# Final aggregation on the tensor engine: stationary operands of the set transposes and count matmuls taken 128 columns wide

A Trainium2 kernel in raw Bass, reviewed for correctness before it was run.

## The reference

~~~python
import numpy as np
import jax
import jax.numpy as jnp
def _softmax(x, axis=-1):
    return jax.nn.softmax(x, axis=axis)
def _gelu(x):
    return jax.nn.gelu(x, approximate=True)
def _silu(x):
    return jax.nn.silu(x)
def _sigmoid(x):
    return jax.nn.sigmoid(x)
def _layernorm(x, axis=-1, eps=1e-05):
    m = jnp.mean(x, axis=axis, keepdims=True)
    v = jnp.var(x, axis=axis, keepdims=True)
    return (x - m) / jnp.sqrt(v + eps)
def _scatter_add(tgt, idx, src, axis=0):
    return tgt.at[idx].add(src)
def _segment_sum(src, seg, n):
    return jax.ops.segment_sum(src, seg, n)
kernel_name = 'mk_gnn_resnorm_d2_gnn_r8_2f79fb'
def setup_inputs(seed: int=0):
    np.random.seed(seed)
    _w = jnp.asarray
    def _rec_inputs():
        import jax
        import jax.numpy as jnp
        _gk = jax.random.key(seed)
        x = -0.0001006 + 1 * jax.random.normal(jax.random.fold_in(_gk, 1), (6250, 96), jnp.float32)
        _s = jax.random.randint(jax.random.fold_in(_gk, 2), (50000,), 0, 6250, jnp.int32)
        _d = jax.random.randint(jax.random.fold_in(_gk, 3), (50000,), 0, 6250, jnp.int32)
        _loop = jnp.arange(6250, dtype=jnp.int32)
        src = jnp.concatenate([_s, _d, _loop])
        dst = jnp.concatenate([_d, _s, _loop])
        _o = jnp.argsort(dst, stable=True)
        src = src[_o]
        dst = dst[_o]
        edge_attr_96 = -4.21973e-06 + 0.0999841 * jax.random.normal(jax.random.fold_in(_gk, 12), (106250, 96), jnp.float32)
        return (x, src, dst, edge_attr_96)
    x, src, dst, edge_attr_96 = _rec_inputs()
    def _L0_gnn_setup():
        import jax, jax.numpy as jnp
        import numpy as np
        N_NODES = 6250
        N_EDGES = 100000
        HID = 96
        def _gelu(x):
            return jax.nn.gelu(x, approximate=False)
        key = jax.random.key(seed)
        ks = jax.random.split(key, 12)
        s = 1.0 / np.sqrt(HID)
        return {'x_feat': jax.random.normal(ks[0], (N_NODES, HID), jnp.float32), 'bases': jax.random.normal(ks[1], (N_EDGES, HID), jnp.float32) * 0.1, 'W_pre': jax.random.normal(ks[2], (HID, HID), jnp.float32) * s, 'b_pre': jax.random.normal(ks[3], (HID,), jnp.float32) * s, 'W1': jax.random.normal(ks[4], (HID, HID), jnp.float32) * s, 'b1': jax.random.normal(ks[5], (HID,), jnp.float32) * s, 'W2': jax.random.normal(ks[6], (HID, HID), jnp.float32) * s, 'b2': jax.random.normal(ks[7], (HID,), jnp.float32) * s, 'src': jax.random.randint(ks[8], (N_EDGES,), 0, N_NODES, jnp.int32), 'dst': jax.random.randint(ks[9], (N_EDGES,), 0, N_NODES, jnp.int32)}
    _L0_gnn_all = _L0_gnn_setup()
    _L0_gnn_in = {k: v for k, v in _L0_gnn_all.items() if k in ('W_pre', 'b_pre', 'W1', 'b1', 'W2', 'b2')}
    del _L0_gnn_all
    def _L1_gnn_setup():
        import jax, jax.numpy as jnp
        import numpy as np
        N_NODES = 6250
        N_EDGES = 100000
        D_IN = 96
        D_OUT = 96
        key = jax.random.key(seed)
        k1, k2, k3, k4, k5, k6 = jax.random.split(key, 6)
        x = jax.random.normal(k1, (N_NODES, D_IN), dtype=jnp.float32)
        edge_index = jax.random.randint(k2, (2, N_EDGES), 0, N_NODES, dtype=jnp.int32)
        W_lin = jax.random.normal(k3, (D_OUT, D_IN), dtype=jnp.float32) * 0.1
        b_lin = jax.random.normal(k4, (D_OUT,), dtype=jnp.float32) * 0.1
        W_root = jax.random.normal(k5, (D_OUT, D_IN), dtype=jnp.float32) * 0.1
        b_root = jax.random.normal(k6, (D_OUT,), dtype=jnp.float32) * 0.1
        return {'x': x, 'edge_index': edge_index, 'W_lin': W_lin, 'b_lin': b_lin, 'W_root': W_root, 'b_root': b_root}
    _L1_gnn_all = _L1_gnn_setup()
    _L1_gnn_in = {k: v for k, v in _L1_gnn_all.items() if k in ('W_lin', 'b_lin', 'W_root', 'b_root')}
    del _L1_gnn_all
    return {'x': x, 'src': src, 'dst': dst, 'edge_attr_96': edge_attr_96, 'L0_gnn_W_pre': _L0_gnn_in['W_pre'], 'L0_gnn_b_pre': _L0_gnn_in['b_pre'], 'L0_gnn_W1': _L0_gnn_in['W1'], 'L0_gnn_b1': _L0_gnn_in['b1'], 'L0_gnn_W2': _L0_gnn_in['W2'], 'L0_gnn_b2': _L0_gnn_in['b2'], 'L1_gnn_W_lin': _L1_gnn_in['W_lin'], 'L1_gnn_b_lin': _L1_gnn_in['b_lin'], 'L1_gnn_W_root': _L1_gnn_in['W_root'], 'L1_gnn_b_root': _L1_gnn_in['b_root']}
def reference(x, src, dst, edge_attr_96, L0_gnn_W_pre, L0_gnn_b_pre, L0_gnn_W1, L0_gnn_b1, L0_gnn_W2, L0_gnn_b2, L1_gnn_W_lin, L1_gnn_b_lin, L1_gnn_W_root, L1_gnn_b_root):
    import jax
    import jax.numpy as jnp
    def _L0_gnn_ref(x_feat, bases, W_pre, b_pre, W1, b1, W2, b2, src, dst):
        import jax, jax.numpy as jnp
        import numpy as np
        N_NODES = 6250
        N_EDGES = 100000
        HID = 96
        def _gelu(x):
            return jax.nn.gelu(x, approximate=False)
        n = x_feat.shape[0]
        h = _gelu(x_feat @ W_pre + b_pre)
        msg = h[src] * bases
        aggr = jax.ops.segment_sum(msg, dst, num_segments=n)
        x = x_feat + aggr
        y = _gelu(_gelu(x @ W1 + b1) @ W2 + b2)
        return x + y
    def _L1_gnn_ref(x, edge_index, W_lin, b_lin, W_root, b_root):
        import jax, jax.numpy as jnp
        import numpy as np
        N_NODES = 6250
        N_EDGES = 100000
        D_IN = 96
        D_OUT = 96
        src, dst = (edge_index[0], edge_index[1])
        n = x.shape[0]
        deg = jax.ops.segment_sum(jnp.ones(src.shape[0], dtype=x.dtype), dst, num_segments=n)
        dinv = jax.lax.rsqrt(jnp.maximum(deg, 1.0))
        norm = dinv[src] * dinv[dst]
        h = x @ W_lin.T + b_lin
        msgs = h[src] * norm[:, None]
        agg = jax.ops.segment_sum(msgs, dst, num_segments=n)
        out = agg + x @ W_root.T + b_root
        return jax.nn.relu(out)
    edge_index = jnp.stack([src, dst])
    x = _layernorm(x + _L0_gnn_ref(x, edge_attr_96, L0_gnn_W_pre, L0_gnn_b_pre, L0_gnn_W1, L0_gnn_b1, L0_gnn_W2, L0_gnn_b2, src, dst), axis=-1)
    x = _layernorm(x + _L1_gnn_ref(x, edge_index, L1_gnn_W_lin, L1_gnn_b_lin, L1_gnn_W_root, L1_gnn_b_root), axis=-1)
    return x
_drawn_inputs = setup_inputs
def setup_inputs(seed=0):
    import zlib
    import numpy as np
    out = dict(_drawn_inputs(seed))
    spreads = {}
    factors = {'L0_gnn_b_pre': 3.805}
    for name, (base, spread) in spreads.items():
        noise = np.random.default_rng([zlib.crc32(name.encode()), seed]).standard_normal(out[name].shape)
        drawn = base * np.exp(spread * noise) if base else spread * noise
        out[name] = jnp.asarray(drawn.astype(out[name].dtype))
    for name, factor in factors.items():
        out[name] = (out[name] * factor).astype(out[name].dtype)
    return out
~~~

## The kernel before

This version passed the check below.

Parts that the change does not touch are left out, as marked.

~~~python
from contextlib import ExitStack
import concourse.bass as bass
from concourse import mybir
F32 = mybir.dt.float32
BF16 = mybir.dt.bfloat16
I32 = mybir.dt.int32
ALU = mybir.AluOpType
ACT = mybir.ActivationFunctionType
AX = mybir.AxisListType
P = 128
N_NODES, D = 6250, 96
N_EDGES = 106250
EPS = 1e-5
UT = 5
GU = 3
BODY_TILES = N_EDGES // P
REM = N_EDGES - BODY_TILES * P
UNITS = BODY_TILES // UT
TAILS = [P] * (BODY_TILES - UNITS * UT) + [REM]
ALL_UNITS = UNITS + 1
COLS = BODY_TILES + 1
WIDE = 52
GROUPS = WIDE + UNITS - WIDE * GU
GT = GU * UT
WIDE_COLS = WIDE * GT
LAST_COL = (UNITS - 1) * UT
WIN = 128
NARROW = 64
WINDOWS = -(-N_NODES // WIN)
GS, ES, MS = 8, 4, 5
EARLY = 8
EARLY_TILES = EARLY * UT
CT = 4
CN = CT * P
NT = -(-N_NODES // P)
NP = NT * P
REST = N_NODES - (NT - 1) * P
WHOLE = tuple(range(0, NT, CT)) + (NT,)
FINE = (0,) + tuple(range(3, NT - 5, CT)) + (NT - 4, NT - 2, NT)
CHUNKS = len(WHOLE) - 1
CUTS = len(FINE) - 1
BATCHES = -(-EARLY_TILES // CT)
XT_AT = (0, 1, 4, 8, CHUNKS)
PHASES = (16, 8)
RATE, RATE_LAST = 1.25, (1.5, 2, 3, 3, 5, 8)
TWO_FROM = 8
LATER = 1
ZS = 5
BY_VECTOR = 2
WD = 5
NW = N_NODES // WD
PAIRS = NW // 2
PK = -(-PAIRS // P)
WK = 2 * PK
KC = NT * WD
BP = 4
BUILDS = -(-PAIRS // BP)
GW = 25
GD = GW * WD
STORES = N_NODES // GD
DN = 2 * GD
SPANS = N_NODES // DN
PS = 8
SPLIT = 12
UPPER = N_NODES - SPLIT * DN
META_AT = 7
BUILD_AT = 9
BUILD_STEP = 0.65
CREDIT = (11.0, 14.0)
LEAST = ((124, 8), (ALL_UNITS - 12, 4), (ALL_UNITS, 2))
SETS = (0, 5, 10, 15, 20, 25, 30, 35, 40, 45, 48, 50)
FINALS = len(SETS) - 1
ROWS = (slice(0, GD // 16 * 16), slice(GD // 16 * 16, GD))
EAGER = 5
EAGER_SPANS = SETS[EAGER] // 2
LOADED = (0, 1, 2, 3, 7, 4, 5, 6)
LOAD_AT, LOAD_STEP = 116, 4
# ... lines 78 to 101 left out
def span_chunk(e):
    return next(c for c in range(CUTS) if FINE[c + 1] * P >= span_end(e))
def phases_of(c):
    return [p for p in range(PHASES[0]) if c < TWO_FROM or p not in (3, 14, 15)]
def schedule():
    order, pieces, runs = [], [], []
    added = [min(last_unit(g) + LATER, ALL_UNITS) for g in range(GROUPS)]
    steps = {u: [] for u in range(ALL_UNITS)}
    at = 0
    for c in range(CUTS - 1):
        at = max(at, added[needed(c) - 1] + 1)
        rate = RATE if c < CUTS - 7 else RATE_LAST[c - (CUTS - 7)]
        phases = phases_of(c)
        for i, p in enumerate(phases):
            steps[min(at + int(i / rate), UNITS)].append((p, c))
        at = at + int((len(phases) - 1) / rate) + 1
    known, summed, apart = 0, [0] * SPANS, [None] * SPANS
    stored = [ALL_UNITS] * STORES
# ... lines 120 to 123 left out
    def begin(e):
# ... lines 125 to 127 left out
        apart[e] = len(runs) if is_apart else None
        runs.append([e, None, is_apart, takes])
        return [(e, c, len(runs) - 1, c == summed[e], c == to - 1) for c in range(summed[e], to)]
    def emit_piece(u):
        e, c, r, first, last = open_run.pop(0)
        order.append(("piece", len(pieces)))
        pieces.append((e, c, r, first, last))
        runs[r][1] = len(pieces) - 1
        summed[e] = c + 1
        if last:
            waiting.append((u, r))
    def pick(u, least):
        best, most = None, least - 1
        for e in range(SPANS):
            ready = span_chunk(e) < known or e >= SPLIT
            if ready and stored[2 * e + 1] + 4 <= u:
                gain = FINE[upto(e)] - FINE[summed[e]]
                if gain > most:
                    best, most = e, gain
        return best
    def flush(u):
        while waiting and waiting[0][0] < u:
            order.append(("dense", waiting.pop(0)[1]))
    def next_piece(u, least):
        if not open_run:
            e = pick(u, least)
            if e is not None:
                while len(waiting) > 2:
                    order.append(("dense", waiting.pop(0)[1]))
                open_run.extend(begin(e))
        if open_run:
            emit_piece(min(u, UNITS))
    for u in range(ALL_UNITS):
        order.append(("unit", u))
        if u >= ALL_UNITS - GS:
            order.append(("back", u - (ALL_UNITS - GS)))
        if u == META_AT:
            order.append(("meta", 0))
        order += [("add", g) for g in range(GROUPS) if added[g] == u]
        flush(u)
        order += [("store", k) for k in range(STORES) if stored[k] == u]
        if u >= LOAD_AT and (u - LOAD_AT) % LOAD_STEP == 0 and (u - LOAD_AT) // LOAD_STEP < len(LOADED):
            order.append(("load", LOADED[(u - LOAD_AT) // LOAD_STEP]))
        credit += CREDIT[u > built]
        pairs = []
        for j in range(BUILDS):
            if BUILD_AT + int(j * BUILD_STEP) == u:
                order.append(("build", j))
                pairs += range(j * BP, min(j * BP + BP, PAIRS))
        slots = max(len(pairs), 2 * CT)
        for i in range(slots):
            for k, (p, c) in enumerate(steps[u]):
                if k * slots // len(steps[u]) == i:
                    order.append(("step0", p, c))
                    if p == phases_of(c)[-1]:
                        known = c + 1
            if i < len(pairs):
                order.append(("pair", pairs[i]))
                for k in range(STORES):
                    if last_pair_of(k) == pairs[i]:
# ... lines 188 to 204 left out
    for p in phases_of(CUTS - 1):
        order.append(("step0", p, CUTS - 1))
        order.extend(("step1",) + step for step in behind.get(p, ()))
    done = [x[2] for x in order if x[0:2] == ("step1", 1)]
# ... lines 209 to 220 left out
def build(nc, x, xT_in, src, dst, first, tile_first, tile_rows, edge, edge_tail, W_pre, b_pre, W1, b1, W2, b2,
          WlinT, b_lin, WrootT, b_root, out):
    with ExitStack() as ctx:
        def sb(name, shape, dt=F32):
            return ctx.enter_context(nc.sbuf_tensor(name, shape, dt))
        def sem(name):
            return ctx.enter_context(nc.semaphore(name))
        def sems(name):
            return [sem(name + "_r0"), sem(name + "_r1")]
        table = [nc.dram_tensor("table_h", (NP, D), F32).ap(),
                 nc.dram_tensor("table_t", (NP, D), F32).ap()]
        x2_hbm = nc.dram_tensor("x2_hbm", (NP, D), F32).ap()
        counts_hbm = nc.dram_tensor("counts_hbm", (STORES, P, NT * GD), BF16).ap()
        early_late = sb("early_late", [P, NT * 3 * D // 2])
        xT = early_late[0:D + 1, 0:NP]
        parts = early_late[:].bitcast(BF16).rearrange("p (a q d) -> p a q d", q=3, d=D)
        counts_raw = sb("counts_raw", [P, 2 * NT * GD // 2])
        counts = counts_raw[:].bitcast(BF16).rearrange("p (s a n) -> p s a n", s=2, n=GD)
        below = counts_raw[:, 0:WK * COLS // 2].bitcast(BF16)
# ... lines 240 to 243 left out
        piece = piece_raw[:].bitcast(BF16).rearrange("p (s h n) -> p s h n", s=PS, h=2)
        hots_raw = sb("hots_raw", [P, 2 * BP * (P + KC)])
        hots = hots_raw[:].bitcast(BF16).rearrange("p (s n) -> p s n", s=2)
        def hot_b(j):
            return hots[:, j % 2, 0:BP * P * 2].rearrange("p (i b w) -> p i b w", i=BP, w=2)
        def hot_k(j):
            return hots[:, j % 2, BP * P * 2:].rearrange("p (i k w) -> p i k w", i=BP, w=2)
        def scratch(raw, q, dt=F32):
            return raw[:, q * WK * P:(q + 1) * WK * P].bitcast(dt).rearrange("p (k e) -> p k e", e=P)
        sel, step_d, step_s = (scratch(piece_raw, q) for q in range(3))
        more_d, more_s, next_d, next_s = (scratch(hots_raw, q // 2)[:, q % 2 * PK:(q % 2 + 1) * PK] for q in range(4))
        is_next = counts_raw[:, PK * 6 * P:PK * 7 * P].rearrange("p (k e) -> p k e", e=P)
        src_i, blk_i = scratch(piece_raw, 0, I32), scratch(piece_raw, 2, I32)
        src_b, src_bf = scratch(hots_raw, 0, I32), scratch(hots_raw, 1)
        valid, key = scratch(piece_raw, 0), scratch(piece_raw, 2)
        sumT = sb("sumT", [D + 1, NP + WIN])
        kb = sb("kb", [P, 2 * WK * P], BF16)
        srcs = sb("srcs", [P, COLS], I32)
        dsts = sb("dsts", [P, COLS], I32)
        base = sb("base", [P, GROUPS], I32)
        rel = sb("rel", [P, COLS])
        taken = sb("taken", [P, GROUPS])
        ident = sb("ident", [P, P])
        iota = sb("iota", [P, 256])
        thr = sb("thr", [P, WK])
        tiles_below = sb("tiles_below", [P, PK])
        widx = sb("widx", [P, PK], I32)
        win_start = sb("win_start", [P, WINDOWS])
        w_pre = sb("w_pre", [D + 1, D])
        w1 = sb("w1", [D, D])
        b1c = sb("b1c", [D, 1])
        w2 = sb("w2", [D + 1, D])
        w_lin = sb("w_lin", [D + 1, D])
        w_root = sb("w_root", [D + 1, D])
        gath = sb("gath", [P, GS * UT, D])
        edg = sb("edg", [P, ES, UT, D])
        msg = sb("msg", [P, MS, UT, D + 1])
        onehot = sb("onehot", [P, MS, UT, WIN])
        rooms = {c: room for room, sets in ((counts_raw[:], (0, 1, 2, 3, 7)), (hots_raw[:], (4, 5, 6)),
                                            (edg[:].rearrange("p s j d -> p (s j d)"), (8, 9, 10)))
                 for c in sets}
        taken_up = {}
        last_counts = []
        for c in range(FINALS):
            tiles = 2 * tiles_of_cut(CUTS - 1) if c < EAGER else tiles_of_cut(CUTS - 1)
            words = (SETS[c + 1] - SETS[c]) * tiles * GD // 2
            at = taken_up.get(id(rooms[c]), 0)
            taken_up[id(rooms[c])] = at + words
            last_counts.append(rooms[c][:, at:at + words].bitcast(BF16).rearrange("p (h n) -> p h n", n=tiles * GD))
        colsT = sb("colsT", [D + 1, CN])
        xTc = sb("xTc", [D + 1, CN])
        xc = sb("xc", [P, CT, D])
        y1 = sb("y1", [D + 1, CN])
        y2 = sb("y2", [P, CT, D])
        x2T = sb("x2T", [D + 1, CN])
        xr = sb("xr", [P, CT, D + 1])
        stage = sb("stage", [P, ZS * UT * D])
        h_out = stage[:, 0:4 * CT * D].rearrange("p (s n) -> p s n", s=4)
        z = stage[:].rearrange("p (s t d) -> p s t d", s=ZS, d=D)
        bns = sb("bns", [P, ZS, UT, 6])
        mean = sb("mean", [P, ZS, UT])
        gap = sb("gap", [P, ZS, UT])
        gap_sq = sb("gap_sq", [P, ZS, UT])
        spread = sb("spread", [P, ZS, UT])
        inv = sb("inv", [P, ZS, UT])
        shift = sb("shift", [P, ZS, UT])
        degs = sb("degs", [P, CT])
        by_degs = sb("by_degs", [P, CT])
        by_spread = sb("by_spread", [P, CT])
        eps_degs = sb("eps_degs", [P, ZS, UT])
        slot_idx = sb("slot_idx", [P, UT], I32)
        dst_f = sb("dst_f", [P, UT])
        extent = sb("extent", [P, 8])
        worst = sb("worst", [1, 4])
        flag = sb("flag", [1, 1], I32)
        def bank(name, shape):
            return ctx.enter_context(nc.psum_tensor(name, shape, F32))
        seg = [bank(f"seg{q}", [P, 512]) for q in range(2)]
        bank_a, bank_b = (bank(f"bank_{q}", [P, 512]) for q in "ab")
        bank_q = [bank(f"bank_q{q}", [P, 512]) for q in range(3)]
        counters = bank("counters", [P, 512])
        iota_ps = counters[:, 0:WIN]
        iota_b = counters[:, WIN:WIN + P].bitcast(BF16).rearrange("p (b w) -> p b w", w=2)
        iota_k = counters[:, WIN + P:WIN + P + KC].bitcast(BF16).rearrange("p (k w) -> p k w", w=2)
        s_pad = sem("s_pad")
        s_ones = sem("s_ones")
        s_init = sem("s_init")
        s_twice = sem("s_twice")
        s_identz = sem("s_identz")
        s_const = sem("s_const")
        s_zero = sem("s_zero")
        s_base = sem("s_base")
        s_xT = [sem(f"s_xT{q}") for q in range(4)]
        s_wpre = sem("s_wpre")
# ... lines 338 to 393 left out
        s_x2 = sem("s_x2")
        s_x2t = sem("s_x2t")
        s_x2T = sem("s_x2T")
        s_tmm = sem("s_tmm")
        s_rmm = sem("s_rmm")
        s_t = sem("s_t")
        s_t1 = sem("s_t1")
        s_parts = sem("s_parts")
        s_xr = sem("s_xr")
        s_shipped = sem("s_shipped")
        s_back = [sem(f"s_back{s}") for s in range(GS)]
        s_aggn = sem("s_aggn")
        s_f = sem("s_f")
        s_shift = sem("s_shift")
        s_y = sem("s_y")
        s_y_rest = sem("s_y_rest")
        s_out = [sem(f"s_out{s}") for s in range(ZS)]
        s_stat = sems("s_stat")
        s_mean = sems("s_mean")
        s_sum = sem("s_sum")
        s_mean_v = sem("s_mean_v")
        s_var = sems("s_var")
        s_sqrt = sems("s_sqrt")
        s_inv = sems("s_inv")
        order, pieces, runs, apart = schedule()
        def before(item, *of):
            return sum(1 for x in order[:order.index(item)] if x[0:len(of)] == of)
        def added_before(item):
            return before(item, "add")
        def rooted_before(item):
            return sum(1 for x in order[:order.index(item)] if x[0] == "step0" and x[1] == phases_of(x[2])[-1])
        last_pair = order.index(("pair", PAIRS - 1))
        one_bank = sum(1 for r in range(len(runs)) if any(
            x[2] == r and order.index(("piece", q)) < last_pair for q, x in enumerate(pieces)))
        def bank_of(r):
            return 2 if r < one_bank else (r - one_bank) % 3
        def sums(r):
            return bank_q[bank_of(r)]
        def run_before(r):
            return max((v for v in range(r) if bank_of(v) == bank_of(r)), default=None)
        def set_nodes(c):
            return slice(SETS[c] * GD, SETS[c + 1] * GD)
        def chunks_of(c):
            return sum(1 for f in range(CUTS) if FINE[f] * P < set_nodes(c).stop)
        def is_apart(k):
            return apart[k // 2] is not None
        def tiles_in(c, cuts=FINE):
            return cuts[c + 1] - cuts[c]
        def again_0(step):
            for c in range(CUTS):
                for p in phases_of(c):
                    step(p, CUTS + c, c)
        def again_1(step):
            for c in range(FINALS):
                for p in range(PHASES[1]):
                    step(p, FINALS + c, c)
        def out_before(n, c):
            each = 16 * len(ROWS)
            return each * (n // FINALS * len(range(c % ZS, FINALS, ZS)) + c // ZS)
        def back_count(n, c):
            return 16 * (n // FINALS * len(range(c % GS, FINALS, GS)) + c // GS + 1)
        def x_count(n):
            return 32 * (n + 1) + 16 * ((n + 1) // CUTS)
        def nodes_of(c, cuts=FINE):
            return slice(cuts[c] * P, cuts[c + 1] * P)
        def tiles_of(c, cuts=FINE):
            return slice(cuts[c], cuts[c + 1])
        def flat(a):
            return a.rearrange("p t d -> p (t d)")
        def rows_of(tab, c, cuts=FINE):
            return tab[nodes_of(c, cuts), :].rearrange("(t p) d -> p t d", p=P)
        def by_tile(bank, tiles, d=D):
            return bank[:, 0:tiles * d].rearrange("p (t d) -> p t d", d=d)
        def place_of(c):
            return (ALL_UNITS + c) % GS
        def back(c):
            return gath[0:GD, place_of(c) * UT:place_of(c) * UT + tiles_in(c, SETS)]
        def by_rows(tab, c):
            return tab[set_nodes(c), :].rearrange("(t p) d -> p t d", p=GD)
        def by_vector(c):
            return c >= FINALS - BY_VECTOR
        def of_its_kind(n, c):
            return n // FINALS * BY_VECTOR + c - (FINALS - BY_VECTOR) if by_vector(c) else \
                n // FINALS * (FINALS - BY_VECTOR) + c
        def set_bank(c):
            return (bank_q[0], bank_q[1], bank_q[2], seg[0], seg[1], bank_a, bank_b)[c % 7]
        def turned_set(c):
            return set_bank(c)[0:GD, 0:tiles_in(c, SETS) * (D + 1)].rearrange("p (t d) -> p t d", d=D + 1)
        def per_node(v, tiles):
            return v.unsqueeze(2).to_broadcast([P, tiles, D])
        def gathers_before(u):
            return sum(16 * len(sizes(v)) for v in range(EARLY, u + 1) if v % GS == u % GS)
        def edges_landed(u):
            return sum(16 * (1 if v < UNITS else len(TAILS)) for v in range(u + 1) if v % ES == u % ES)
        def batch(b):
            return range(b * CT, min((b + 1) * CT, EARLY_TILES))
# ... lines 490 to 505 left out
        def _(sp):
# ... lines 507 to 511 left out
            sp.dma_start(dsts[:, 0:COLS - 1], dst[0]).then_inc(s_dst, 16)
            sp.dma_start(base[:], first.partition_broadcast(P)).then_inc(s_dst, 16)
            sp.dma_start(dsts[0:REM, COLS - 1:COLS], dst[1]).then_inc(s_dst, 16)
            sp.dma_start(srcs[:, EARLY_TILES:COLS - 1], src[0][:, EARLY_TILES:]).then_inc(s_src, 16)
# ... lines 516 to 525 left out
            def load_x(n, c):
                if n > 0:
                    sp.wait_ge(s_zx, n)
                whole = tiles_in(c) - (c == CUTS - 1)
                sp.dma_start(xc[:, 0:whole], x[FINE[c] * P:(FINE[c] + whole) * P, :].rearrange("(t p) d -> p t d", p=P)
                             ).then_inc(s_xc, 16)
                cols = min(tiles_in(c) * P, N_NODES - FINE[c] * P)
                sp.dma_start(xTc[0:D, 0:cols], xT_in[:, FINE[c] * P:FINE[c] * P + cols]).then_inc(s_xc, 16)
                if c == CUTS - 1:
                    sp.dma_start(xc[0:REST, whole], x[N_NODES - REST:N_NODES, :]).then_inc(s_xc, 16)
# ... lines 536 to 553 left out
            def load_piece(q):
# ... lines 555 to 557 left out
                if q >= PS:
                    sp.wait_ge(s_used, q - PS + 1)
                cols = slice(FINE[c] * GD, FINE[c + 1] * GD)
                sp.dma_start(piece[:, q % PS, :, 0:tiles_in(c) * GD],
                             counts_hbm[2 * e:2 * e + 2, :, cols].rearrange("h b n -> b h n")
                             ).then_inc(s_piece[q % PS], 16)
            def load_last(c):
# ... lines 565 to 571 left out
                else:
                    sp.wait_ge(s_msg, ALL_UNITS)
                cols = slice(FINE[CUTS - 2 if c < EAGER else CUTS - 1] * GD, NT * GD)
                sp.dma_start(last_counts[c], counts_hbm[SETS[c]:SETS[c + 1], :, cols].rearrange("h b n -> b h n")
                             ).then_inc(s_load[c], 16)
            def load_back(n, c):
                sp.wait_ge(s_xr, 16 * (n // FINALS * CUTS + chunks_of(c)))
                if c >= GS:
                    sp.wait_ge(s_f, n - GS + 1)
# ... lines 581 to 649 left out
        def _(pool):
            pool.iota(iota[:], [[1, 256]], base=0, channel_multiplier=0,
                      allow_small_or_imprecise_dtypes=True)
            pool.iota(thr[:].rearrange("p (k w) -> p k w", w=2), [[2 * P * WD, PK], [WD, 2]], base=0,
                      channel_multiplier=2 * WD, allow_small_or_imprecise_dtypes=True)
            pool.memset(ident[:], 0.0).then_inc(s_identz, 1)
            pool.wait_ge(s_identz, 1)
            pool.affine_select(out=ident[:], in_=ident[:], compare_op=ALU.not_equal, fill=1.0, base=0,
# ... lines 658 to 825 left out
        def general_dve(dve, r, rows):
            if r == 0:
                dve.memset(sumT[:], 0.0).then_inc(s_cleared, 1)
                dve.wait_ge(s_cleared, 1)
                dve.wait_ge(s_const, 2)
# ... lines 831 to 867 left out
        def node_stage_0(dve, p, n, c):
# ... lines 869 to 932 left out
            if p == phases_of(c)[-1]:
                dve.wait_ge(s_rmm, n + 1)
                dve.wait_ge(s_x1, n + 1)
                if n < CUTS:
                    dve.wait_ge(s_add, added_before(("step0", p, c)))
                dve.tensor_copy(sumT[0:D, nodes_of(c)], second_bank(c)[0:D, 0:tiles * P]).then_inc(s_base, 1)
        def node_stage_1(dve, p, n, c):
            s, tiles = c % ZS, tiles_in(c, SETS)
# ... lines 941 to 983 left out
        def _(dve):
# ... lines 985 to 1011 left out
            for c in range(CUTS):
                if taken_at[c + 1] > taken_at[c]:
                    dve.memset(taken[:, taken_at[c]:taken_at[c + 1]], float(P * FINE[c]))
            dve.memset(sumT[:], 0.0).then_inc(s_zero, 1)
            dve.wait_ge(s_dst, 3 * 16)
            dve.memset(rel[:], 0.0).then_inc(s_rel, 1)
# ... lines 1018 to 1075 left out
            def add(g):
# ... lines 1077 to 1084 left out
                if rooted_before(("add", g)) > 0:
                    dve.wait_ge(s_base, rooted_before(("add", g)))
                w = reach(g)
                dve.tensor_tensor(sumT[:, bass.ds(b, w)], sumT[:, bass.ds(b, w)],
# ... lines 1089 to 1155 left out
            def dense(r):
# ... lines 1157 to 1161 left out
                else:
                    total = sumT[0:D, e * DN:e * DN + DN]
                    dve.wait_ge(s_base, span_chunk(e) + 1)
                    dve.wait_ge(s_add, added_before(("dense", r)))
                if r > 0:
                    dve.wait_ge(s_dense, r)
                if takes is not None:
                    dve.tensor_tensor(total, total, high, ALU.add).then_inc(s_taken, 1)
                    dve.wait_ge(s_taken, sum(1 for v in runs[:r + 1] if v[3] is not None))
                dve.wait_ge(s_used, q + 1)
                if is_apart and not any(v[0] == e and v[2] for v in runs[:r]):
# ... lines 1173 to 1199 left out
        def _(pe):
            pe.wait_ge(s_wpre, 32)
            def hold(semaphore, value):
                pe.wait_ge(semaphore, value)
                pe.ldweights(w_pre[:].bitcast(BF16)[:, 0:P])
            parts_known = [0]
            def hold_parts(c):
                if c + 1 > parts_known[0]:
                    hold(s_parts, c + 1)
                    parts_known[0] = c + 1
            def product(bank, left_T, w, tiles):
# ... lines 1211 to 1214 left out
            for c in range(CHUNKS):
                if c in XT_AT:
                    hold(s_xT[XT_AT.index(c)], 16)
                    hold(s_ones, XT_AT.index(c) + 1)
                if c >= 2:
                    pe.wait_ge(s_h, c - 1)
# ... lines 1221 to 1223 left out
            for b in range(BATCHES + 1):
                if b < BATCHES:
                    if b > 0:
                        hold(s_xrows_kept, b)
                    pe.wait_ge(s_xrows[b], 16 * len(batch(b)))
                    for t, tile in enumerate(batch(b)):
                        last = pe.transpose(bank_a[0:D, t * P:(t + 1) * P], gath[:, tile, :], ident[:])
                    last.then_inc(s_xrows_turned, 1)
                if b > 0:
                    c = CHUNKS + b - 1
                    if b == BATCHES:
                        hold(s_xrows_kept, b)
                    pe.wait_ge(s_h, c - 1)
                    product((bank_b, bank_q[0])[c % 2], (x2T, y1)[(b - 1) % 2], w_pre, len(batch(b - 1))
# ... lines 1238 to 1240 left out
            def unit(u):
                g = group_of(u)
                hold(s_oh, u + 1)
                if u == first_unit(g) and g >= 2:
                    hold(s_add, g - 1)
                pe.wait_ge(s_msg, u + 1)
                n = len(sizes(u))
# ... lines 1248 to 1254 left out
            def turn_windows():
                hold(s_h, CHUNKS + BATCHES)
                pe.wait_ge(s_merge, 8)
                banks = (bank_q[0], bank_q[1], bank_q[2], bank_a, bank_b)
                for i in range(2 * WK):
                    last = pe.transpose(banks[i // 4][:, i % 4 * P:(i % 4 + 1) * P],
                                        (key, src_bf)[i // WK][:, i % WK, :], ident[:])
                    if i % 4 == 3:
                        last.then_inc(s_turned, 1)
                hold(s_kb, 4)
                pe.wait_ge(s_ext, 4)
                for q, col in enumerate((3, 4, 5, 2)):
                    last = pe.transpose(bank_a[0:1, q * P:(q + 1) * P], extent[:, col:col + 1], ident[:])
                last.then_inc(s_extT, 1)
            def count_pair(m):
                j, i = m // BP, m % BP
                if i == 0:
                    hold(s_hots, j + 1)
                if m < 3:
                    pe.wait_ge(s_kb, (1, 2, 5)[m])
# ... lines 1275 to 1280 left out
            def begin_run(r):
                if run_before(r) is not None:
                    hold(s_dense, run_before(r) + 1)
                elif bank_of(r) == 2:
                    hold(s_kb, 3)
                else:
                    hold(s_kept, PAIRS)
            def sum_piece(q):
                e, c, r, first, last = pieces[q]
                if first:
                    begin_run(r)
                hold_parts(c)
                pe.wait_ge(s_piece[q % PS], 16 * (q // PS + 1))
                for i in range(tiles_in(c)):
                    rows = piece[:, q % PS, :, i * GD:(i + 1) * GD]
                    for part in range(3):
                        mm = pe.matmul(sums(r)[0:D, 0:DN], parts[:, FINE[c] + i, part, :], rows,
                                       start=(first and i == 0 and part == 0),
                                       stop=(last and i == tiles_in(c) - 1 and part == 2))
                mm.then_inc(s_used, 1)
            def step_0(p, n, c):
                tiles = tiles_in(c)
                if p == 1:
                    if n > 0:
                        hold(s_t, n)
                        hold(s_base, n)
                    else:
                        hold(s_kb, 5)
                        hold(s_flag, 1)
                    pe.wait_ge(s_x1, n + 1)
                    pe.matmul(bank_a[0:D, 0:tiles * P], w1[:], colsT[0:D, 0:tiles * P],
                              start=True, stop=True).then_inc(s_y1mm, 1)
                if p == (1 if c >= TWO_FROM else 3):
                    if c < TWO_FROM:
                        pe.wait_ge(s_y1, n + 1)
                    else:
                        pe.wait_ge(s_kept, PAIRS)
                    for t in range(tiles):
                        last = pe.transpose(second_bank(c)[:, t * (D + 1):(t + 1) * (D + 1)],
                                            colsT[:, t * P:(t + 1) * P], ident[0:D + 1, 0:D + 1])
                    last.then_inc(s_x1n, 1)
                if p == 5:
                    if c < TWO_FROM:
                        hold(s_zx, n + 1)
                    pe.wait_ge(s_y1, n + 1)
                    product(bank_a, y1, w2, tiles).then_inc(s_y2mm, 1)
                if p == 10:
                    pe.wait_ge(s_x2, n + 1)
                    for t in range(tiles):
                        last = pe.transpose(second_bank(c)[0:D + 1, t * P:(t + 1) * P], xr[:, t, :], ident[:])
                    last.then_inc(s_x2t, 1)
                if p == 12:
                    pe.wait_ge(s_x2T, n + 1)
                    product(bank_a, x2T, w_lin, tiles).then_inc(s_tmm, 1)
                if p == (12 if c >= TWO_FROM else 14):
                    if c < TWO_FROM:
                        pe.wait_ge(s_t, n + 1)
                    pe.matmul(second_bank(c)[0:D, 0:tiles * P], w_root[:], x2T[:, 0:tiles * P],
                              start=True, stop=True).then_inc(s_rmm, 1)
            def turn_set(n, c):
                if n < FINALS:
                    hold(s_dense, len(runs))
                    hold(s_add, GROUPS)
                    hold(s_base, chunks_of(c))
                else:
                    pe.wait_ge(s_ladd[1], ALL_UNITS * WINDOWS + 1)
                if c >= 7:
                    hold(s_f, n - 6)
                elif c >= 5:
                    hold(s_t, n // FINALS * CUTS + CUTS)
                    hold(s_base, n // FINALS * CUTS + CUTS)
                tiles = tiles_in(c, SETS)
                for t in range(tiles):
                    k = SETS[c] + t
                    last = pe.matmul(set_bank(c)[0:GD, t * (D + 1):(t + 1) * (D + 1)],
                                     sumT[:, k * GD:(k + 1) * GD], ident[0:D + 1, 0:D + 1], start=(t == 0),
                                     stop=(n >= FINALS and t == tiles - 1), is_transpose=True)
                    if n < FINALS and is_apart(k):
                        last = pe.matmul(set_bank(c)[0:GD, t * (D + 1):t * (D + 1) + D],
                                         upper[:, k * GD - SPLIT * DN:(k + 1) * GD - SPLIT * DN], ident[0:D, 0:D],
                                         start=False, stop=False)
                return last
            def add_counts(c, f):
                hold_parts(f)
                pe.wait_ge(s_load[c], 16)
                first = FINE[CUTS - 2 if c < EAGER else CUTS - 1]
                tiles = tiles_in(c, SETS)
                for t in reversed(range(tiles)):
                    if f < CUTS - 1 and (SETS[c] + t) // 2 >= EAGER_SPANS:
                        continue
                    for i in range(FINE[f], FINE[f + 1]):
                        for part in range(3):
                            last = pe.matmul(set_bank(c)[0:GD, t * (D + 1):t * (D + 1) + D],
                                             last_counts[c][:, t, (i - first) * GD:(i - first + 1) * GD],
                                             parts[:, i, part, :], start=False,
                                             stop=((f, t, i, part) == (CUTS - 1, 0, NT - 1, 2)))
                return last
            def step_1(p, n, c):
                if p == 0:
                    last = turn_set(n, c)
                    if n >= FINALS:
                        last.then_inc(s_aggn, 1)
                if p == 1 and n < FINALS:
                    add_counts(c, CUTS - 2)
                if p == 2 and n < FINALS:
                    add_counts(c, CUTS - 1).then_inc(s_aggn, 1)
            for item in order:
                what = item[0]
                if what == "unit":
                    unit(item[1])
                elif what == "meta":
                    turn_windows()
                elif what == "pair":
                    count_pair(item[1])
                elif what == "piece":
                    sum_piece(item[1])
                elif what == "step0":
                    step_0(item[1], item[2], item[2])
                elif what == "step1":
                    step_1(item[1], item[2], item[2])
            flag_reg = left_flag(pe)
            with pe.If_ne(flag_reg, 0):
                for r in range(2):
                    rows = (D + 1, D)[r]
                    def general_unit(g, ks, r=r, rows=rows):
                        tiles = len(ks)
                        with pe.Fori(0, WINDOWS) as w:
                            if r == 0:
                                pe.wait_ge(s_lmsg, g + 2)
                            else:
                                pe.wait_ge(s_lgath[1], g * (16 * UT) + 16 * tiles)
                            pe.wait_ge(s_loh[r], g * WINDOWS + w + 1)
                            pe.wait_ge(s_ladd[r], g * WINDOWS + w + 1)
                            for j, k in enumerate(ks):
                                values = msg[0:k, 0, j, 0:rows] if r == 0 else gath[0:k, j, 0:rows]
                                last = pe.matmul(seg[0][0:rows, 0:WIN], values, onehot[0:k, 0, j, :],
# ... lines 1417 to 1422 left out
def kernel(**inputs):
# ... lines 1424 to 1436 left out
    arrays = {
        "x": a["x"], "xT": a["x"].T,
        "src_body": src_body, "src_tail": src_tail, "dst_body": dst_body, "dst_tail": dst_tail,
        "first": a["dst"][[first_unit(g) * UT * P for g in range(GROUPS)]], "tile_first": a["dst"][::P],
        "tile_rows": np.concatenate([rows[t:COLS + t] for t in range(3) for rows in (dst_rows, src_rows)], axis=1),
        "edge": edge_body.reshape(UNITS * P, UT * D), "edge_tail": a["edge_attr_96"][UNITS * UT * P:],
# ... lines 1443 to 1450 left out
    d = {k: nc.dram_tensor(f"in_{k}", v.shape, mybir.dt.from_np(v.dtype), kind="ExternalInput").ap()
         for k, v in arrays.items()}
    out = nc.dram_tensor("out_y", (N_NODES, D), F32, kind="ExternalOutput").ap()
    build(nc, d["x"], d["xT"], (d["src_body"], d["src_tail"]), (d["dst_body"], d["dst_tail"]),
          d["first"], d["tile_first"], d["tile_rows"], d["edge"], d["edge_tail"], d["W_pre"], d["b_pre"],
          d["W1"], d["b1"], d["W2"], d["b2"],
          d["WlinT"], d["b_lin"], d["WrootT"], d["b_root"], out)
# ... lines 1458 to 1460 left out
~~~

## The change

The last stage turns each set of 125-node blocks from `sumT` into a PSUM bank and adds the remaining neighbour counts times `parts`. This version takes the stationary operands at the full 128 columns instead of 125, so that the bf16 count blocks qualify for the fast weight load. The three extra output rows land on partitions 125 to 127 of the bank, which `turned_set` does not read. A flat view of each set's counts, `full_width`, lets a block run on into its neighbour, and the last block of a set stays at 125 columns.

~~~diff
--- before.py
+++ after.py
@@ -282,15 +282,16 @@
         rooms = {c: room for room, sets in ((counts_raw[:], (0, 1, 2, 3, 7)), (hots_raw[:], (4, 5, 6)),
                                             (edg[:].rearrange("p s j d -> p (s j d)"), (8, 9, 10)))
                  for c in sets}
         taken_up = {}
-        last_counts = []
+        last_counts, full_width = [], []
         for c in range(FINALS):
             tiles = 2 * tiles_of_cut(CUTS - 1) if c < EAGER else tiles_of_cut(CUTS - 1)
             words = (SETS[c + 1] - SETS[c]) * tiles * GD // 2
             at = taken_up.get(id(rooms[c]), 0)
             taken_up[id(rooms[c])] = at + words
             last_counts.append(rooms[c][:, at:at + words].bitcast(BF16).rearrange("p (h n) -> p h n", n=tiles * GD))
+            full_width.append(rooms[c][:, at:at + words].bitcast(BF16))
         colsT = sb("colsT", [D + 1, CN])
         xTc = sb("xTc", [D + 1, CN])
         xc = sb("xc", [P, CT, D])
         y1 = sb("y1", [D + 1, CN])
@@ -432,10 +433,10 @@
         def run_before(r):
             return max((v for v in range(r) if bank_of(v) == bank_of(r)), default=None)
         def set_nodes(c):
             return slice(SETS[c] * GD, SETS[c + 1] * GD)
-        def chunks_of(c):
-            return sum(1 for f in range(CUTS) if FINE[f] * P < set_nodes(c).stop)
+        def chunks_of(c, more=0):
+            return sum(1 for f in range(CUTS) if FINE[f] * P < set_nodes(c).stop + more)
         def is_apart(k):
             return apart[k // 2] is not None
         def tiles_in(c, cuts=FINE):
             return cuts[c + 1] - cuts[c]
@@ -1340,9 +1341,9 @@
             def turn_set(n, c):
                 if n < FINALS:
                     hold(s_dense, len(runs))
                     hold(s_add, GROUPS)
-                    hold(s_base, chunks_of(c))
+                    hold(s_base, chunks_of(c, P - GD))
                 else:
                     pe.wait_ge(s_ladd[1], ALL_UNITS * WINDOWS + 1)
                 if c >= 7:
                     hold(s_f, n - 6)
@@ -1351,10 +1352,10 @@
                     hold(s_base, n // FINALS * CUTS + CUTS)
                 tiles = tiles_in(c, SETS)
                 for t in range(tiles):
                     k = SETS[c] + t
-                    last = pe.matmul(set_bank(c)[0:GD, t * (D + 1):(t + 1) * (D + 1)],
-                                     sumT[:, k * GD:(k + 1) * GD], ident[0:D + 1, 0:D + 1], start=(t == 0),
+                    last = pe.matmul(set_bank(c)[:, t * (D + 1):(t + 1) * (D + 1)],
+                                     sumT[:, k * GD:k * GD + P], ident[0:D + 1, 0:D + 1], start=(t == 0),
                                      stop=(n >= FINALS and t == tiles - 1), is_transpose=True)
                     if n < FINALS and is_apart(k):
                         last = pe.matmul(set_bank(c)[0:GD, t * (D + 1):t * (D + 1) + D],
                                          upper[:, k * GD - SPLIT * DN:(k + 1) * GD - SPLIT * DN], ident[0:D, 0:D],
@@ -1368,11 +1369,13 @@
                 for t in reversed(range(tiles)):
                     if f < CUTS - 1 and (SETS[c] + t) // 2 >= EAGER_SPANS:
                         continue
                     for i in range(FINE[f], FINE[f + 1]):
+                        at = (t * (NT - first) + i - first) * GD
+                        wide = P if at + P <= tiles * (NT - first) * GD else GD
                         for part in range(3):
-                            last = pe.matmul(set_bank(c)[0:GD, t * (D + 1):t * (D + 1) + D],
-                                             last_counts[c][:, t, (i - first) * GD:(i - first + 1) * GD],
+                            last = pe.matmul(set_bank(c)[0:wide, t * (D + 1):t * (D + 1) + D],
+                                             full_width[c][:, at:at + wide],
                                              parts[:, i, part, :], start=False,
                                              stop=((f, t, i, part) == (CUTS - 1, 0, NT - 1, 2)))
                 return last
             def step_1(p, n, c):
~~~

## The check

The check is the build for the chip, then a run in the instruction-level simulator with its race detector on. The run must end, and the outputs must be finite and agree with the reference within bounds. The ways it can end:

A. it passes
B. a data race: two accesses to the same memory (SBUF, PSUM or DRAM) that nothing orders, a PSUM bank conflict among them
C. a semaphore race: a wait that different increments can meet, or an increment or clear that is not ordered with a wait and can change what the wait sees
D. deadlock or hang: instructions wait on each other for ever, whether the build finds the cycle, the simulator stops, or the run times out
E. NaN or inf turns up in an output or on the way
F. wrong values: finite, but they differ from the reference by more than the check allows
G. a read of memory that was never written or still holds another tile's data, or an access out of bounds
H. the build refuses the kernel: no space, an operand or instruction that the hardware rules do not allow, or a check of the builder such as low-precision accumulation
I. the chip stops the program with an error

## The review, before the run

Constants used: GD=125, NT=49, NP=6272. `FINE` is 0,3,7,…,43,45,47,49, so CUTS=14. `SETS` gives FINALS=11.

**Reads of `sumT` past the block.** `sumT[:, k * GD:k * GD + P]` reads three columns of the next block.
- Bounds: the largest k is 49, so the read ends at 6125+128=6253. The tensor has NP+WIN=6400 columns.
- Initialised: `dve.memset(sumT[:], 0.0)` covers everything. The base copy through `nodes_of(c)` reaches column 6272.
- Ordering: the visible writers of those columns are the group adds, the dense sums and the base copies. `hold(s_add, GROUPS)` and `hold(s_dense, len(runs))` wait for all of the first two, not only this set's.
- Base copies: `chunks_of(c, P - GD)` counts chunks that start below stop+3. The stops are 625, 1250, 1875, 2500, 3125, 3750, 4375, 5000, 5625, 6000 and 6250. The nearest chunk starts are 4992 (already below 5000) and 6016 (above 6003).
- No wait value therefore changes from the earlier version, and the old waits already covered the three columns. Set 9 waits for 13 chunks, which reach column 6016. No new deadlock can arise.

**Reads of the counts past the block.** A row of `last_counts[c]` holds 4·125 elements for the eager sets and 2·125 for the others, which is `(NT - first) * GD`. So `at = (t * (NT - first) + i - first) * GD` is the same address as before.
- The flat region holds 2500 elements for c<5, 1250 for c=5..8, 750 for c=9 and 500 for c=10. Each equals `tiles * (NT - first) * GD`, and the halving into words is exact.
- The last block of an eager set starts at 2375. 2375+128=2503 exceeds 2500, so `wide` falls back to 125. Every other block ends inside its own region, the last blocks of sets 5 to 10 by the same fallback.
- One DMA fills the whole region, and `pe.wait_ge(s_load[c], 16)` waits for all of it. The overrun therefore reads landed data of the same set, even where k=24 is skipped for the earlier cut.
- Regions of different sets do not touch: 5625 of 6125 words in `counts_raw`, 2500 of 2984 in `hots_raw`, 1250 of 1920 in `edg`.

**PSUM rows 125 to 127.**
- Bank width is 5·97=485 columns, within 512.
- The rows lie in the quadrant of partitions 96 to 127, which the old write already touched. The zero region cleared by `start=(t == 0)` is unchanged (Trainium skill, "PSUM — Partial Sum Buffer").
- Every 128-row accumulation follows a 128-row transpose into the same columns, so it adds onto written rows. The 125-row matmuls, `upper` and the last block, add onto a subset.
- `turned_set` reads `[0:GD]`, so no visible reader uses the extra rows.
- Bank reuse still waits on `s_f`, `s_t`, `s_base` and `s_dense`. An earlier access to rows 125 to 127 of these columns would come from an instruction that also covers lower rows, which the old write had to be ordered against.

**Numerics.** Each output row depends only on its own stationary column, so rows 0 to 124 keep the same products in the same order. Columns 6250 to 6252 come from the padded nodes. The padded rows of `parts` already enter the K=128 contraction of tile 48, where a NaN would have spoiled the earlier version, so padding is very likely finite.

**Builder rules.** Output [128, 97] matches stationary [97, 128] and identity [97, 97]. Output [wide, 96] matches stationary [128, wide] and moving [128, 96]. The closing `stop` still falls on t=0, i=48, part 2.

**The fallback path** uses the wide transpose too. It stays in bounds and sits behind `s_ladd[1]`.

**Least trusted place.** `full_width[c][:, at:at + wide]` starts at an odd bf16 element whenever `at` is an odd multiple of 125. A full 128-column bf16 weight now triggers the fast load, which reads 32 bits at a time. The old operand began at the same addresses, and element alignment is the stated legality rule (Trainium skill, "SBUF — State Buffer"). Only an unstated fast-load rule could refuse it.

Chances: A 90%, B 3%, C 0.5%, D 0.5%, E 1%, F 1.5%, G 1%, H 2%, I 0.5%.
Forecast: A

## The result

The version passed the check. It also gave the right result on a Trainium2 chip.

## An earlier try

An earlier version of this change produced NaN or inf:

~~~text
NonfiniteError: edg has 2 nan elements, 0.01220703125%
~~~

From that version to this one:

~~~diff
--- before.py
+++ after.py
@@ -282,21 +282,21 @@
         rooms = {c: room for room, sets in ((counts_raw[:], (0, 1, 2, 3, 7)), (hots_raw[:], (4, 5, 6)),
                                             (edg[:].rearrange("p s j d -> p (s j d)"), (8, 9, 10)))
                  for c in sets}
         taken_up = {}
         last_counts, full_width = [], []
         for c in range(FINALS):
             tiles = 2 * tiles_of_cut(CUTS - 1) if c < EAGER else tiles_of_cut(CUTS - 1)
             words = (SETS[c + 1] - SETS[c]) * tiles * GD // 2
             at = taken_up.get(id(rooms[c]), 0)
-            taken_up[id(rooms[c])] = at + words + 2
+            taken_up[id(rooms[c])] = at + words
             last_counts.append(rooms[c][:, at:at + words].bitcast(BF16).rearrange("p (h n) -> p h n", n=tiles * GD))
-            full_width.append(rooms[c][:, at:at + words + 2].bitcast(BF16))
+            full_width.append(rooms[c][:, at:at + words].bitcast(BF16))
         colsT = sb("colsT", [D + 1, CN])
         xTc = sb("xTc", [D + 1, CN])
         xc = sb("xc", [P, CT, D])
         y1 = sb("y1", [D + 1, CN])
         y2 = sb("y2", [P, CT, D])
         x2T = sb("x2T", [D + 1, CN])
         xr = sb("xr", [P, CT, D + 1])
         stage = sb("stage", [P, ZS * UT * D])
         h_out = stage[:, 0:4 * CT * D].rearrange("p (s n) -> p s n", s=4)
@@ -1365,21 +1365,22 @@
                 hold_parts(f)
                 pe.wait_ge(s_load[c], 16)
                 first = FINE[CUTS - 2 if c < EAGER else CUTS - 1]
                 tiles = tiles_in(c, SETS)
                 for t in reversed(range(tiles)):
                     if f < CUTS - 1 and (SETS[c] + t) // 2 >= EAGER_SPANS:
                         continue
                     for i in range(FINE[f], FINE[f + 1]):
                         at = (t * (NT - first) + i - first) * GD
+                        wide = P if at + P <= tiles * (NT - first) * GD else GD
                         for part in range(3):
-                            last = pe.matmul(set_bank(c)[:, t * (D + 1):t * (D + 1) + D],
-                                             full_width[c][:, at:at + P],
+                            last = pe.matmul(set_bank(c)[0:wide, t * (D + 1):t * (D + 1) + D],
+                                             full_width[c][:, at:at + wide],
                                              parts[:, i, part, :], start=False,
                                              stop=((f, t, i, part) == (CUTS - 1, 0, NT - 1, 2)))
                 return last
             def step_1(p, n, c):
                 if p == 0:
                     last = turn_set(n, c)
                     if n >= FINALS:
                         last.then_inc(s_aggn, 1)
                 if p == 1 and n < FINALS:
~~~

## Which parts matter

Each of these was run through the same check:

- the change without its part at lines 293 to 293 (from `colsT = sb("colsT", [D + 1, CN])`) of the kernel before: was refused by the build ("IndexError: list index out of range /   line 1199, in build: @block.tensor /   line 1402, in _: step_1(item[1], item[2], item[2])")

## Why

**The block at the end of each set decides it, and the earlier try shows how.** That try gave every region two more 32-bit words, `at + words + 2`, and always read `full_width[c][:, at:at + P]`. The DMA in `load_last` fills only `last_counts[c]`, which is `words` long. The last block of a set starts 125 elements before the end of those words, so a 128-wide read took three bf16 elements that this DMA never wrote.

In `edg` those bytes had held edge attributes. The room starts as `sb("edg", [P, ES, UT, D])` in fp32 and is read here through `bitcast(BF16)`. The low half of an fp32 word is arbitrary bits, and as bf16 it can be a NaN.

The message fits: 2 elements at 0.01220703125% means 16384 elements, which is one 128 by 128 operand. The message names `edg`, the operand. The bad columns feed output rows 125 to 127 only, which `turned_set` does not read. The run failed all the same.

**The heart of the repair is one line, whose `wide` then bounds the output rows and the operand.** `wide = P if at + P <= tiles * (NT - first) * GD else GD` takes 128 columns only while they end inside the set's own counts. For the first five sets the bound is 2500. The last block starts at 2375, and 2503 is too far, so it stays at 125. For sets 8, 9 and 10, in `edg`, the last blocks start at 1125, 625 and 375 against bounds of 1250, 750 and 500, and they fall back too. Every other overrun lands in the next block of the same set. One DMA fills the whole set, and `pe.wait_ge(s_load[c], 16)` waits for all of it.

**The three extra columns of `sumT`.** `sumT[:, k * GD:k * GD + P]` ends at 6253 at most, inside NP+WIN=6400. `dve.memset(sumT[:], 0.0)` initialises them. `hold(s_add, GROUPS)` and `hold(s_dense, len(runs))` wait for every add and every dense sum. `chunks_of(c, P - GD)` states the need for the base copies. By the numbers no chunk starts between a set's end and three columns past it, so the wait values are the same as before. The pass is therefore no test of that argument; other values of `SETS` or `FINE` could need it.

**PSUM rows 125 to 127.** The transpose now writes all 128 rows with `start=(t == 0)` before any 128-row matmul with `start=False` adds to them. Widening only the count matmuls would have added onto rows that this group never wrote. That was not run.

**Rows 0 to 124 keep their values.** Each depends on its own stationary column alone, and those columns hold the same data in the same order.

**What stays open.** The run without the `full_width.append` line stopped with `IndexError: list index out of range`. It shows only that the list must be filled. Which set in `edg` raised the NaN is not shown. Whether any run entered the fallback path, and whether the wider operands saved time, is not shown either.

## On a chip

A simulator pass leaves open whether the chip's fast weight load accepts bf16 blocks that start at odd multiples of 125 elements. The Trainium skill's page "TensorE: Matmul & The Clock Gate" gives the trigger as 128 weights of a type other than fp32 and states no start-alignment rule. The right result on Trainium2 closes the question of values for this kernel but does not show that the fast load was used.

## The review in hindsight

The forecast of A was right. The step that decided it was: "2375+128=2503 exceeds 2500, so `wide` falls back to 125. Every other block ends inside its own region." The earlier try failed at the same kind of block, the last of a set, but in `edg`, which holds sets 8 to 10 with bounds of 1250, 750 and 500; nothing held the width back there. The next step was needed too: "One DMA fills the whole region", which makes every remaining overrun a read of landed counts.

The review also showed that `chunks_of(c, P - GD)` changes no wait value, so that part could neither cause nor cure a fault here.

Its place of least trust, the odd bf16 start under the fast weight load, was a fair doubt, and the chip run answered it as to values. The review did not say what lies past the last region in `edg`: old fp32 data seen as bf16. That omission did not affect the forecast, because no count block reaches those bytes.

## What to carry to other kernels

When an operand is widened past its data to reach a faster shape, work out the last block of every region and ask which instruction wrote the extra elements. Reserving extra space does not initialise it: in a reused fp32 buffer read as bf16, old mantissa halves can be NaN, and the simulator stopped on them here although they fed only output rows that `turned_set` does not read. Let a block overrun only into written data that the reader's waits cover, check who owns and reads the extra output rows, and keep the narrow form for the block at the end.
